# A change to a kernel

A Trainium2 kernel in raw Bass. Each change is traced through the code before it is run; then its result is given, and at the end why.

## The inputs

The reference program's inputs, by name, type and shape:

~~~text
L0_attn_hidden_states: float32 [32, 256, 128]
L0_attn_Wq: float32 [128, 128]
L0_attn_bq: float32 [128]
L0_attn_Wk: float32 [128, 128]
L0_attn_bk: float32 [128]
L0_attn_Wv: float32 [128, 128]
L0_attn_bv: float32 [128]
L0_attn_rel_bias: float32 [32, 16]
L0_ffn_w_up: float32 [512, 128]
L0_ffn_w_down: float32 [128, 512]
L1_attn_w_attn: float32 [128, 384]
L1_attn_b_attn: float32 [384]
L1_attn_w_proj: float32 [128, 128]
L1_attn_b_proj: float32 [128]
L1_ffn_Wr: float32 [128, 8]
L1_ffn_W1: float32 [8, 128, 512]
L1_ffn_b1: float32 [8, 512]
L1_ffn_W2: float32 [8, 512, 128]
L1_ffn_b2: float32 [8, 128]
L2_attn_W_in: float32 [512, 128]
L2_attn_conv_w: float32 [256, 1, 4]
L2_attn_conv_b: float32 [256]
L2_attn_W_x: float32 [96, 256]
L2_attn_W_dt: float32 [256, 64]
L2_attn_b_dt: float32 [256]
L2_attn_log_A: float32 [256, 16]
L2_attn_D_param: float32 [256]
L2_attn_W_out: float32 [128, 256]
L2_attn_ln_w: float32 [128]
L2_attn_ln_b: float32 [128]
L2_ffn_router_weight: float32 [32, 128]
L2_ffn_e_score_bias: float32 [32]
L2_ffn_gate_up_proj: float32 [32, 128, 128]
L2_ffn_down_proj: float32 [32, 128, 64]
L2_ffn_shared_gate_w: float32 [128, 128]
L2_ffn_shared_up_w: float32 [128, 128]
L2_ffn_shared_down_w: float32 [128, 128]
L3_attn_Wz: float32 [128, 128]
L3_attn_bz: float32 [128]
L3_attn_Wh: float32 [128, 128]
L3_attn_bh: float32 [128]
L3_attn_swish_beta: float32 []
L3_attn_ln_gamma: float32 [128]
L3_attn_ln_beta: float32 [128]
L3_ffn_U1: float32 [128, 32]
L3_ffn_V1: float32 [32, 512]
L3_ffn_b1: float32 [512]
L3_ffn_U2: float32 [512, 32]
L3_ffn_V2: float32 [32, 128]
L3_ffn_b2: float32 [128]
~~~

## The kernel

This version passes the check below. Parts that the changes do not touch are left out, as marked.

~~~python
import math
from contextlib import ExitStack
import numpy as np
import concourse.bass as bass
from concourse import mybir
F32 = mybir.dt.float32
BF16 = mybir.dt.bfloat16
HOST_BF16 = mybir.dt.np(BF16)
ALU = mybir.AluOpType
ACT = mybir.ActivationFunctionType
AX = mybir.AxisListType
P = 128
B, S, D = 32, 256, 128
TILES = B * S // P
TB = S // P
H, DH = 16, 8
EPS = 1e-5
def wait(eng, sem, value):
    if not isinstance(value, int) or value > 0:
        eng.wait_ge(sem, value)
def waits(eng, *pairs):
    pairs = [(sem, v if isinstance(v, int) else eng.snap(v)) for sem, v in pairs]
    for sem, v in pairs:
        wait(eng, sem, v)
class Scope:
# ... lines 26 to 28 left out
    def sb(self, name, shape, dt=F32):
        return self.ctx.enter_context(self.nc.sbuf_tensor(f"{self.name}_{name}", shape, dt))
    def ps(self, name, shape, dt=F32):
        return self.ctx.enter_context(self.nc.psum_tensor(f"{self.name}_{name}", shape, dt))
    def sem(self, name):
        self.sems.append(self.nc.alloc_semaphore(name=f"{self.name}_{name}"))
        return self.sems[-1]
# ... lines 36 to 42 left out
        sc = Scope(nc, ctx, name)
        tmp, dif, var, nvar = (sc.sb(n, [P, TILES]) for n in ("tmp", "dif", "var", "nvar"))
        step, var_ready, root_ready = sc.sem("step"), sc.sem("var_ready"), sc.sem("root_ready")
# ... lines 46 to 85 left out
def pipeline(eng, step, n, lead, unroll=2, back=0, peel=1):
    def static(g):
        step(g, g % unroll, lambda off: 0 <= g + off < n)
    start = peel + back + (n - lead - back - peel) % unroll
    rounds = (n - lead - start) // unroll
    for g in range(-lead, start):
        static(g)
    with eng.Fori(0, rounds) as i:
        for k in range(unroll):
            step(i * unroll + (start + k), (start + k) % unroll, lambda off: True)
    for g in range(n - lead, n + back):
        static(g)
G = 4
GT = G * P
GROUPS = TILES // G
def attention(nc, res, name, w, causal):
    x, mean, rstd, stats = res["x"], res["mean"], res["rstd"], res["stats"]
    scale = 1.0 / math.sqrt(DH)
# ... lines 104 to 107 left out
    with ExitStack() as ctx:
        sc = Scope(nc, ctx, name)
# ... lines 110 to 162 left out
        with nc.Block() as block:
# ... lines 164 to 178 left out
                def step(b, k, a, x_, m, c, p):
                    if m:
                        kb = (k + 1) % BUF
                        wait(sp, s["mrow_ready"], b + 2)
                        sp.dma_start(Qp[kb][MROW:MROW + 3, :, :], mrow[kb % 2][:, :]).then_inc(s["mpacked"], 16)
                    if a:
                        kb = (k + 3) % BUF
                        wait(sp, s["split_done"], b + 4)
                        sp.dma_start(packing.rearrange("i c e h q -> (e h) (i c) q"),
                                     parts[:].rearrange("p i (c q) -> p (i c) q", c=2)).then_inc(s["written"], 16)
                        wait(sp, s["written"], 16 * (b + 4))
                        row = [[H * S, DH], [1, H * S]]
                        for j in range(3):
                            r = slice(j * 3 * DH, (j + 1) * 3 * DH)
                            sp.dma_start(Qp[kb][r], bass.AP(packing.tensor, 0, [[2 * PART, 3], *row]))\
                                .then_inc(s["packed"], 16)
                            sp.dma_start(Kp[kb][r], bass.AP(packing.tensor, (2 * j + 1) * PART, [[0, 3], *row]))\
                                .then_inc(s["packed"], 16)
# ... lines 197 to 210 left out
                def step(b, k, a, x_, m, c, p):
                    if not a:
                        return
                    bb = b + 3
                    wait(g, s["written"], 16 * bb)
                    wait(g, s["first_part"], bb + 1)
                    for out, name in ((rest[:], "seq"), (parts[:, 1, :], "seq")):
                        nc.gpsimd.tensor_tensor(out, qk32[:], parts[:, 0, :], ALU.subtract).then_inc(s[name], 1)
                    wait(g, s["seq"], 2 * bb + 2)
                    wait(g, s["packed"], 6 * 16 * bb)
                    wait(g, s["pv_done"], 16 * b)
                    nc.gpsimd.tensor_tensor(parts[:, 2, :], rest[:], parts[:, 1, :], ALU.subtract)\
                        .then_inc(s["split_done"], 1)
                run_steps(g, step)
            @block.scalar
            def _(act):
# ... lines 227 to 234 left out
                def split(bb):
# ... lines 236 to 243 left out
                    nc.scalar.activation(parts[:, 0], qk32[:], ACT.Copy).then_inc(s["first_part"], 1)
                def evac(b, c):
                    wait(act, s["pv_done"], 16 * b + 4 * c + 4)
                    wait(act, s["ot_mm"], 4 * b + c - 1)
                    nc.scalar.activation(osb[c % 2][:], O[c % 2][:, 0:S], ACT.Copy).then_inc(s["o_ev"], 1)
                def step(b, k, a, x_, m, c, p):
                    for j in range(8):
                        if m and j == 3:
                            wait(act, s["mt_mm"], b + 2)
                            wait(act, s["mpacked"], 16 * b)
                            nc.scalar.activation(mrow[(k + 1) % 2][:], mps[0:NPART * H, :], ACT.Copy).then_inc(s["mrow_ready"], 1)
                        if causal and p and j == 4:
                            wait(act, s["yt_mm"], b)
                            nc.scalar.activation(yT[:], TURN[:, 0:S], ACT.Copy).then_inc(s["yt_ev"], 1)
                        if c:
                            for h in (2 * j, 2 * j + 1):
                                wait(act, s["se_mm"], 16 * b + h + 1)
                                wait(act, s["pv_done"], 16 * b + h + 1 - NP)
                                nc.scalar.activation(Pr[h % NP][:, 0:K0Q + K1Q], Se[h % 2][:, 0:K0Q + K1Q],
                                                     ACT.Exp).then_inc(s["exp_done"], 1)
# ... lines 264 to 273 left out
            def _(v):
# ... lines 275 to 316 left out
                def step(b, k, a, x_, m, c, p):
                    if a:
                        bb = b + 3
                        wait(v, s["xn_used"], bb - 1)
                        for t in range(TB):
                            nc.vector.tensor_scalar(xn[(k + 3) % 2][:, t], x[:, TB * bb + t],
                                                    mean[:, bass.ds(TB * bb + t, 1)],
                                                    rstd[:, bass.ds(TB * bb + t, 1)],
                                                    ALU.subtract, ALU.mult).then_inc(s["xn_ready"], 1)
# ... lines 326 to 364 left out
            def _(pe):
# ... lines 366 to 385 left out
                def scores(b, k, h):
                    wait(pe, s["exp_done"], 16 * b + h - 1)
                    Q, K, out = Qp[k], Kp[k], Se[h % 2]
# ... lines 389 to 423 left out
                def claim(use, b):
                    at = order.index(use)
                    for n, u in enumerate(order):
                        off, sem, times = uses[u]
                        done = b + off + (1 if n < at else 0)
                        ahead = 1 if u == "R" else 0
                        if isinstance(b, int):
                            wait(pe, s[sem], times * max(0, min(done, B)) + ahead)
                        elif n == (at - 1) % len(order) or (use == "T" and u == "V"):
                            wait(pe, s[sem], times * done + ahead)
                def step(b, k, a, x_, m, c, p):
# ... lines 435 to 438 left out
                    for j in range(8):
# ... lines 440 to 483 left out
                        if a and j == 0:
                            wait(pe, s["xn_ready"], 2 * bb + 2)
# ... lines 486 to 511 left out
class BiasSetup:
    def __init__(self, nc, sc, w, bmax, bexp, BAND, banks):
        self.nc, self.w, self.bmax, self.bexp, self.BAND = nc, w, bmax, bexp, BAND
        self.NPART, self.N = NPART, N = 3, 512
# ... lines 516 to 523 left out
        (self.loaded, self.made, self.got, self.seq, self.stored, self.placed, self.crows_stored) = (
            sc.sem("bias_" + n) for n in "loaded made got seq stored placed crows_stored".split())
        self.LP = [bank[0:H, :] for bank in banks]
    def load(self, sp):
        sp.dma_start(self.rel[:], self.w["rel"]).then_inc(self.loaded, 16)
        sp.dma_start(self.hot[:], self.w["hot"]).then_inc(self.loaded, 16)
    def place(self, sp):
        NPART, N, lparts = self.NPART, self.N, self.lparts
# ... lines 532 to 542 left out
    def look_up(self, pe):
        pe.wait_ge(self.loaded, 32)
# ... lines 545 to 548 left out
        N, line, lrest, lparts, seq = self.N, self.line, self.lrest, self.lparts, self.seq
# ... lines 550 to 566 left out
def attention_constants():
    bf = HOST_BF16
# ... lines 569 to 584 left out
def normed(nc, v, res, out, g, rstd, inc):
    for t in range(G):
        nc.vector.tensor_scalar(out[:, t], res["x"][:, G * g + t], res["mean"][:, bass.ds(G * g + t, 1)],
                                rstd[:, bass.ds(G * g + t, 1)], ALU.subtract, ALU.mult).then_inc(inc, 1)
# ... lines 589 to 591 left out
def ternary_ffn(nc, res, name, w):
    x, ident = res["x"], res["ident"]
    C = 4
    norm_factors(nc, res, name + "n", then="rms")
    with ExitStack() as ctx:
        sc = Scope(nc, ctx, name)
# ... lines 598 to 607 left out
        U = [sc.ps(f"U{i}", [P, GT]) for i in range(3)]
        OUT = [sc.ps(f"OUT{i}", [P, G, D]) for i in range(2)]
        SS = sc.ps("SS", [P, 512])
        xn_ready, xn_used, xt_ready, up_mm, gelu, sq_done, ss_mm, ms_ready, rms_ready, inv_ready, down_mm, added, half_ready, summed = (
            sc.sem(n) for n in "xn_ready xn_used xt_ready up_mm gelu sq_done ss_mm ms_ready rms_ready inv_ready down_mm added half_ready summed".split())
# ... lines 613 to 644 left out
            def step(g, k, on):
                if on(1):
                    wait(q, summed, 2 * g)
                    for c in range(C):
                        h = hT[(k + 1) % 2][:, c]
                        wait(q, gelu, C * (g + 1) + c + 1)
                        nc.gpsimd.tensor_tensor(sq[(k + 1) % 2][:, c], h, h, ALU.mult).then_inc(sq_done, 1)
                if on(0):
                    wait(q, ms_ready, g + 1)
                    nc.gpsimd.tensor_tensor(rms[:], ms[:], half[:], ALU.pow).then_inc(rms_ready, 1)
            pipeline(q, step, GROUPS, 2)
        @block.scalar
        def _(act):
            def step(g, k, on):
                if on(2):
                    wait(act, xn_used, g + 3)
                    wait(act, up_mm, C * (g + 1))
                    nc.scalar.activation(xnT[k][:], T[:], ACT.Copy).then_inc(xt_ready, 1)
                if on(1):
                    wait(act, sq_done, C * g)
                    wait(act, down_mm, g)
                    for c in range(C):
                        n = C * (g + 1) + c
                        wait(act, up_mm, n + 1)
                        nc.scalar.activation(hT[(k + 1) % 2][:, c], U[(C * (k + 1) + c) % 2][:],
                                             ACT.Gelu).then_inc(gelu, 1)
            pipeline(act, step, GROUPS, 2)
        @block.tensor
        def _(pe):
            def step(g, k, on):
                if on(2):
                    wait(pe, xn_ready, G * (g + 3))
# ... lines 677 to 701 left out
def quantize(nc, res, name, w, wu, wd):
    with ExitStack() as ctx:
# ... lines 704 to 708 left out
        loaded, summed, spread, seq = (tmp.sem(n) for n in "loaded summed spread seq".split())
# ... lines 710 to 712 left out
        def _(sp):
            sp.dma_start(wu[:], w["up"]).then_inc(loaded, 16)
            sp.dma_start(wd[:], w["down"]).then_inc(loaded, 16)
        @block.scalar
        def _(act):
            act.wait_ge(loaded, 32)
# ... lines 719 to 748 left out
def lowrank_ffn(nc, res, name, w, out):
    x, ident = res["x"], res["ident"]
    C, R = 4, 32
    norm_factors(nc, res, name + "n")
    with ExitStack() as ctx:
        sc = Scope(nc, ctx, name)
# ... lines 755 to 766 left out
        U = [sc.ps(f"U{i}", [P, GT]) for i in range(3)]
        OUT = sc.ps("OUT", [P, G, D])
        loaded, xn_ready, xn_used, xt_ready, p_mm, p_ready, up_mm, gelu, q_mm, q_ready, out_mm, added, stored = (
            sc.sem(n) for n in "loaded xn_ready xn_used xt_ready p_mm p_ready up_mm gelu q_mm q_ready out_mm added stored".split())
# ... lines 771 to 773 left out
        def _(sp):
            for dst, n in loads:
                sp.dma_start(dst[:], w[n]).then_inc(loaded, 16)
# ... lines 777 to 780 left out
            sp.wait_ge(stored, GROUPS * 16)
        @block.vector
        def _(v):
            def step(g, k, on):
                if on(1):
                    wait(v, p_mm, g + 2)
                    wait(v, up_mm, C * (g + 1))
                    nc.vector.tensor_copy(pT[:], PP[:]).then_inc(p_ready, 1)
                if on(0):
                    wait(v, q_mm, g + 1)
                    wait(v, out_mm, g)
                    nc.vector.tensor_copy(qT[:], QQ[:]).then_inc(q_ready, 1)
                if on(3):
                    wait(v, xn_used, g + 2)
                    normed(nc, v, res, xn[(k + 1) % 2], g + 3, res["rstd"], xn_ready)
                if on(0):
                    wait(v, out_mm, g + 1)
                    xs = x[:, bass.ds(G * g, G), :]
                    nc.vector.tensor_tensor(xs, xs, OUT[:], ALU.add).then_inc(added, 1)
            pipeline(v, step, GROUPS, 3)
        @block.scalar
        def _(act):
            act.wait_ge(loaded, 16 * len(loads))
            def step(g, k, on):
                if on(2):
                    wait(act, xn_used, g + 3)
                    wait(act, p_mm, g + 2)
                    nc.scalar.activation(xnT[:], T[:], ACT.Copy).then_inc(xt_ready, 1)
                if on(1):
                    wait(act, q_mm, g)
                    for c in range(C):
                        n = C * (g + 1) + c
                        wait(act, up_mm, n + 1)
                        nc.scalar.activation(hT[(k + 1) % 2][:, c], U[c % 2][:], ACT.Gelu_apprx_tanh,
                                             bias=b1[:, c:c + 1]).then_inc(gelu, 1)
            pipeline(act, step, GROUPS, 2)
        @block.tensor
        def _(pe):
            pe.wait_ge(loaded, 16 * len(loads))
            def step(g, k, on):
# ... lines 821 to 824 left out
                if on(2):
                    wait(pe, xn_ready, G * (g + 3))
# ... lines 827 to 851 left out
def min_gru(nc, res, name, w):
    x, ident = res["x"], res["ident"]
    NB = GT // S
    norm_factors(nc, res, name + "n")
    with ExitStack() as ctx:
        sc = Scope(nc, ctx, name)
# ... lines 858 to 873 left out
        (loaded, nb, xn_ready, xn_used, xt_ready, z_mm, h_mm, gates, swished, seq, y_ready, turned, vseq, ve_ready, root_ready,
         yn_ready, yg_ready, added) = (sc.sem(n) for n in names)
# ... lines 876 to 878 left out
        def _(sp):
            for dst, n in loads:
                sp.dma_start(dst[:], w[n]).then_inc(loaded, 16)
        @block.scalar
        def _(act):
            act.wait_ge(nb, 2)
            def step(g, k, on):
                if on(2):
                    wait(act, xn_used, g + 3)
                    wait(act, h_mm, g + 2)
                    nc.scalar.activation(xnT[:], T[:], ACT.Copy).then_inc(xt_ready, 1)
                if on(1):
                    wait(act, seq, 3 * (g + 1) + 3)
                    nc.scalar.activation(sg[:], h[:], ACT.Sigmoid, scale=swish[:]).then_inc(swished, 1)
                if on(2):
                    wait(act, z_mm, g + 3)
                    wait(act, y_ready, g + 1)
                    nc.scalar.activation(keep[k][:], Z[k][:], ACT.Sigmoid, bias=nbz[:], scale=-1.0).then_inc(gates, 1)
                    nc.scalar.activation(gate[k][:], Z[k][:], ACT.Sigmoid, bias=bz[:]).then_inc(gates, 1)
# ... lines 898 to 901 left out
            def step(g, k, on):
                if on(0):
                    wait(q, ve_ready, g + 1)
                    nc.gpsimd.tensor_tensor(root[:], ve[:], power[:], ALU.pow).then_inc(root_ready, 1)
                    wait(q, yn_ready, G * (g + 1))
                    nc.gpsimd.tensor_tensor(yg[:], yn[:], gamma[:], ALU.mult).then_inc(yg_ready, 1)
                    wait(q, yg_ready, 2 * g + 1)
                    nc.gpsimd.tensor_tensor(yg[:], yg[:], beta[:], ALU.add).then_inc(yg_ready, 1)
            pipeline(q, step, GROUPS, 2)
        @block.vector
        def _(v):
            nc.vector.memset(power[:], -0.5).then_inc(nb, 1)
            v.wait_ge(loaded, 16 * len(loads))
# ... lines 915 to 959 left out
        def _(pe):
            pe.wait_ge(loaded, 16 * len(loads))
            def step(g, k, on):
                if on(2):
                    wait(pe, xn_ready, G * (g + 3))
                    wait(pe, xt_ready, g + 2)
                    for t in range(G):
                        last = nc.tensor.transpose(T[:, t * P:t * P + P], xn[k][:, t], ident[:])
                    last.then_inc(xn_used, 1)
                    wait(pe, xt_ready, g + 3)
                    wait(pe, gates, 2 * (g + 1))
                    nc.tensor.matmul(Z[k][:], wz[:], xnT[:], start=True, stop=True).then_inc(z_mm, 1)
                    wait(pe, seq, 3 * g + 2)
                    nc.tensor.matmul(HH[k][:], wh[:], xnT[:], start=True, stop=True).then_inc(h_mm, 1)
                if on(1):
                    wait(pe, y_ready, g + 2)
                    wait(pe, yn_ready, G * g)
                    for t in range(G):
                        last = nc.tensor.transpose(Y[(k + 1) % 2][:, t], yT[(k + 1) % 2][:, t * P:t * P + P], ident[:])
                    last.then_inc(turned, 1)
            pipeline(pe, step, GROUPS, 2)
def expert_choice(nc, res, name, w):
    x, ident = res["x"], res["ident"]
    E, C = 8, 4
    K = 2 * TILES * P // E
    norm_factors(nc, res, name + "n")
    with ExitStack() as outer:
# ... lines 987 to 990 left out
        big = so.sem("big")
# ... lines 992 to 994 left out
        with ExitStack() as ctx:
# ... lines 996 to 1003 left out
            U = [sc.ps(f"U{i}", [P, GT]) for i in range(3)]
            OUT = [sc.ps(f"OUT{i}", [P, G, D]) for i in range(2)]
            xn_ready, xn_used, xt_ready, up_mm, gelu, down_mm, added, bsplit, bias_ready = (
                sc.sem(n) for n in "xn_ready xn_used xt_ready up_mm gelu down_mm added bsplit bias_ready".split())
# ... lines 1008 to 1028 left out
                def step(g, j, e, more, nxt):
                    n = g * E + e
                    if e == 2 and more:
                        norm_group(g + 1)
                    wait(v, down_mm, n + 1)
                    wait(v, added, n * G)
                    for t in range(G):
                        xs = x[:, g * G + t]
                        nc.vector.scalar_tensor_tensor(out=xs, in0=OUT[e % 2][:, t],
                                                       scalar=wts[:, g * G + t, e:e + 1], in1=xs,
                                                       op0=ALU.mult, op1=ALU.add).then_inc(added, 1)
                    if e == E - 1:
                        wait(v, added, n * G + G)
                        row_stats(nc, res, g)
                by_group(v, step, GROUPS, E)
            @block.scalar
            def _(act):
                def evac(g, j):
                    wait(act, xn_used, g + 1)
                    wait(act, up_mm, g * (E * C) - E * C)
                    nc.scalar.activation(xnT[j][:], T[:], ACT.Copy).then_inc(xt_ready, 1)
# ... lines 1050 to 1058 left out
                def step(g, j, e, more, nxt):
                    if e == 2 and more:
                        evac(g + 1, 1 - j)
                    if nxt:
                        gelus(nxt[0], nxt[2])
                by_group(act, step, GROUPS, E)
            @block.tensor
            def _(pe):
                def turn(g):
                    wait(pe, xn_ready, g * G + G)
# ... lines 1069 to 1083 left out
                def step(g, j, e, more, nxt):
                    n = g * E + e
                    if e == 2 and more:
                        turn(g + 1)
                    if nxt:
                        up(*nxt)
                    wait(pe, gelu, n * C + C)
                    wait(pe, added, n * G - G)
                    nc.tensor.matmul(OUT[e % 2][:], onesb[:], b2p[:, e:e + 1].to_broadcast([3, G, P]),
                                     start=True, stop=False)
                    for t in range(G):
                        for c in range(C):
                            last = nc.tensor.matmul(OUT[e % 2][:, t], hT[e % 2][:, c, t * P:t * P + P], w2[:, e, c],
                                                    start=False, stop=(t == G - 1 and c == C - 1))
                    last.then_inc(down_mm, 1)
# ... lines 1099 to 1111 left out
def router_scores(nc, res, so, name, w, wts, E, loads):
    x, ident = res["x"], res["ident"]
    with ExitStack() as ctx:
        sc = Scope(nc, ctx, name + "r")
# ... lines 1116 to 1120 left out
        LG = [sc.ps(f"LG{i}", [P, 512]) for i in range(2)]
        loaded, xn_ready, xn_used, xt_ready, lg_mm, copied, seq, exped = (
            sc.sem(n) for n in "loaded xn_ready xn_used xt_ready lg_mm copied seq exped".split())
        block = ctx.enter_context(nc.Block())
        @block.sync
        def _(sp):
            sp.dma_start(wr[:], w["wr"]).then_inc(loaded, 16)
            loads(sp)
        @block.scalar
        def _(act):
            def step(g, k, on):
                if on(1):
                    wait(act, xn_used, g + 2)
                    wait(act, lg_mm, g)
                    nc.scalar.activation(xnT[(k + 1) % 2][:], T[(k + 1) % 2][:], ACT.Copy).then_inc(xt_ready, 1)
            pipeline(act, step, GROUPS, 2)
            act.wait_ge(seq, 2)
            nc.scalar.activation(wts[:], wts[:], ACT.Exp).then_inc(exped, 1)
        @block.tensor
        def _(pe):
            pe.wait_ge(loaded, 16)
            def step(g, k, on):
                if on(1):
                    wait(pe, xn_ready, G * (g + 2))
                    wait(pe, xt_ready, g)
                    for t in range(G):
                        last = nc.tensor.transpose(T[(k + 1) % 2][:, t * P:t * P + P], xn[(k + 1) % 2][:, t], ident[:])
                    last.then_inc(xn_used, 1)
                if on(0):
                    wait(pe, xt_ready, g + 1)
                    wait(pe, copied, g - 1)
                    for t in range(G):
                        last = nc.tensor.matmul(LG[k][:, t * E:t * E + E], xnT[k][:, t * P:t * P + P], wr[:],
                                                start=True, stop=True)
                    last.then_inc(lg_mm, 1)
            pipeline(pe, step, GROUPS, 2)
        @block.vector
        def _(v):
            def step(g, k, on):
                if on(2):
                    wait(v, xn_used, g + 1)
                    normed(nc, v, res, xn[k], g + 2, res["rstd"], xn_ready)
                if on(0):
                    wait(v, lg_mm, g + 1)
                    nc.vector.tensor_copy(wts[:, bass.ds(g * G, G), :],
                                          LG[k][:, 0:G * E].rearrange("p (t e) -> p t e", t=G)).then_inc(copied, 1)
            pipeline(v, step, GROUPS, 2)
            v.wait_ge(copied, GROUPS)
# ... lines 1169 to 1178 left out
def choose(nc, res, name, w, wts, E, K):
    BL = TILES * E // P
    U32 = mybir.dt.uint32
    with ExitStack() as ctx:
        sc = Scope(nc, ctx, name + "c")
        same, before = sc.sb("same", [P, P]), sc.sb("before", [P, P])
# ... lines 1185 to 1188 left out
        TT, CT, BT = sc.ps("TT", [P, BL, P]), sc.ps("CT", [P, 512]), sc.ps("BT", [P, BL, P])
        loaded, turned, seq, counted, total, off_mm, chosen, back = (
            sc.sem(n) for n in "loaded turned seq counted total off_mm chosen back".split())
# ... lines 1192 to 1195 left out
        def _(sp):
            sp.dma_start(same[:], w["same"]).then_inc(loaded, 16)
            sp.dma_start(before[:], w["before"]).then_inc(loaded, 16)
        @block.tensor
        def _(pe):
# ... lines 1201 to 1204 left out
            pe.wait_ge(loaded, 32)
# ... lines 1206 to 1214 left out
            last.then_inc(back, 1)
        @block.vector
        def _(v):
# ... lines 1218 to 1254 left out
            v.wait_ge(back, 1)
# ... lines 1256 to 1259 left out
    before = same & (r[:, None] < r[None, :])
    return {"same": same.astype(np.float32), "before": before.astype(np.float32)}
def routed_experts(nc, res, name, w):
    x, ident = res["x"], res["ident"]
    E, PAIRS, TOP = 32, 16, 6
    NQ = PAIRS + 1
    norm_factors(nc, res, name + "n")
    with ExitStack() as ctx:
        sc = Scope(nc, ctx, name)
        wg, wu, wd = (sc.sb(n, [P, NQ, P]) for n in ("wg", "wu", "wd"))
        wr, bias, fresh = sc.sb("wr", [P, E]), sc.sb("bias", [P, G, E]), sc.sb("fresh", [P, G, E])
        sel = sc.sb("sel", [3 * E, PAIRS, P], BF16)
# ... lines 1272 to 1283 left out
        GB = [sc.ps(f"GB{i}", [P, GT]) for i in range(2)]
        UB = [sc.ps(f"UB{i}", [P, GT]) for i in range(2)]
        CB, M0 = sc.ps("CB", [P, GT]), sc.ps("M0", [P, GT])
        OUT = [sc.ps(f"OUT{i}", [P, G, D]) for i in range(2)]
        names = ("loaded weights zeroed xn_ready xn_used xt_ready lg_mm rseq exp_in exped comb_ready ct_mm ct_read cseq c_ready "
                 "g_mm u_mm silu mseq mul_done down_mm added").split()
        s = {n: sc.sem(n) for n in names}
        block = ctx.enter_context(nc.Block())
        loads = [(wr, "wr"), (bias, "bias"), (fresh, "fresh"), (sel, "sel")]
        NR = 16
        @block.sync
        def _(sp):
            for dst, n in loads:
                sp.dma_start(dst[:], w[n]).then_inc(s["loaded"], 16)
# ... lines 1298 to 1300 left out
        def _(v):
            nc.vector.memset(zero[:], 0.0).then_inc(s["zeroed"], 1)
            v.wait_ge(s["loaded"], 16 * len(loads))
# ... lines 1304 to 1309 left out
            def norm_group(b):
                wait(v, s["xn_used"], b)
                normed(nc, v, res, xn, b, res["rstd"], s["xn_ready"])
# ... lines 1313 to 1351 left out
            def finish(g, j):
                wait(v, s["down_mm"], g * NQ + NQ)
                xs = x[:, bass.ds(g * G, G), :]
# ... lines 1355 to 1360 left out
            def step(g, j, q, more, nxt):
                n, k = g * NQ + q, (j + q) % 2
                if more:
                    if q == 0:
                        norm_group(g + 1)
                    if q in (4, 6, 8, 10):
                        (router_a, router_b, router_c, router_d)[q // 2 - 2](g + 1)
                wait(v, s["silu"], n + 1)
                wait(v, s["u_mm"], n + 1)
                wait(v, s["down_mm"], n - 1)
                if q < PAIRS:
                    nc.vector.tensor_tensor(sg[k][:], sg[k][:], UB[k][:], ALU.mult).then_inc(s["mseq"], 1)
                    wait(v, s["mseq"], g * PAIRS + (q + 1))
                    nc.vector.tensor_tensor(hm[k][:], sg[k][:], CB[:], ALU.mult).then_inc(s["mul_done"], 1)
                else:
                    nc.vector.tensor_tensor(hm[k][:], sg[k][:], UB[k][:], ALU.mult).then_inc(s["mul_done"], 1)
                if q == 1 and not (isinstance(g, int) and g == 0):
                    finish(g - 1, 1 - j)
            by_group(v, step, GROUPS, NQ)
            finish(GROUPS - 1, (GROUPS - 1) % 2)
        @block.gpsimd
        def _(pool):
# ... lines 1383 to 1393 left out
            def step(g, j, q, more, nxt):
                if q == 12 and more:
                    split(g + 1, 1 - j)
            by_group(pool, step, GROUPS, NQ)
        @block.scalar
        def _(act):
            def evac(b, j):
                wait(act, s["xn_used"], b + 1)
                wait(act, s["u_mm"], b * NQ - NQ)
                nc.scalar.activation(xnT[j][:], M0[:], ACT.Copy).then_inc(s["xt_ready"], 1)
            def exps(b):
                wait(act, s["exp_in"], b + 1)
                nc.scalar.activation(e[:], e[:], ACT.Exp).then_inc(s["exped"], 1)
            def weights(b, j):
# ... lines 1408 to 1410 left out
                nc.scalar.activation(cf[:], M0[0:3 * E, :], ACT.Copy).then_inc(s["ct_read"], 1)
                nc.scalar.activation(cb[j][:], M0[0:3 * E, :], ACT.Copy).then_inc(s["ct_read"], 1)
# ... lines 1413 to 1421 left out
            def step(g, j, q, more, nxt):
                if more:
                    if q == 1:
                        evac(g + 1, 1 - j)
                    if q == 5:
                        exps(g + 1)
                    if q == 11:
                        weights(g + 1, 1 - j)
                if nxt:
                    silus(*nxt)
            by_group(act, step, GROUPS, NQ)
        @block.tensor
        def _(pe):
            pe.wait_ge(s["loaded"], 16 * len(loads))
            pe.wait_ge(s["zeroed"], 1)
            def turn(b):
                wait(pe, s["xn_ready"], b * G + G)
# ... lines 1439 to 1455 left out
            def up(g, j, q):
# ... lines 1457 to 1461 left out
                if q < PAIRS:
# ... lines 1463 to 1465 left out
                    last = nc.tensor.matmul(CB[:], sel[:, q], cb[j][:], start=True, stop=True)
# ... lines 1467 to 1491 left out
            by_group(pe, step, GROUPS, NQ)
def routed_constants():
    sel = np.zeros((96, 16, P), HOST_BF16)
    for r in range(96):
        q, half = (r % 32) // 2, (r % 32) % 2
        sel[r, q, 64 * half:64 * half + 64] = 1.0
    fresh = np.ones((P, G, 32), np.float32)
    fresh[:, :, 0] = 0.0
    return {"sel": sel, "fresh": fresh}
def state_space(nc, res, name, w):
    x, ident = res["x"], res["ident"]
    NB, N, CH = GT // S, 16, 2
    norm_factors(nc, res, name + "n", then="norm")
    with ExitStack() as ctx:
        sc = Scope(nc, ctx, name)
        win, cw, wk = sc.sb("win", [P, 4, P]), sc.sb("cw", [P, 4, CH * P]), sc.sb("wk", [P, 4, CH * P])
        wdl, wbc, wdt, wout = (sc.sb(n, [P, CH, P]) for n in ("wdl", "wbc", "wdt", "wout"))
        cbias, bdt, dpar = (sc.sb(n, [P, CH]) for n in ("cbias", "bdt", "dpar"))
        lnw, lnb = sc.sb("lnw", [P, 1]), sc.sb("lnb", [P, 1])
        la, A = sc.sb("la", [P, CH, N]), sc.sb("A", [P, CH, N])
        sel = sc.sb("sel", [P, 2 * N, P], BF16)
        PADW = S + 3
        xn = sc.sb("xn", [P, G, D])
        xnp = sc.sb("xnp", [P, NB, PADW])
        u = [sc.sb(f"u{i}", [P, CH, GT]) for i in range(2)]
        sz = [sc.sb(f"sz{i}", [P, CH, GT]) for i in range(2)]
        dtA = [sc.sb(f"dtA{i}", [P, CH, GT]) for i in range(2)]
        dtu = [sc.sb(f"dtu{i}", [P, CH, GT]) for i in range(2)]
        et = sc.sb("et", [P, CH, GT])
        dtl, bf, br = sc.sb("dtl", [P, GT]), sc.sb("bf", [P, GT]), sc.sb("br", [P, GT])
# ... lines 1522 to 1528 stand in the diff
        hc = [[sc.sb(f"hc{i}{c}", [P, GT]) for c in range(CH)] for i in range(Q)]
# ... lines 1530 to 1539 stand in the diff
        loads = [(win, "win"), (cw, "cw"), (wdl, "wdl"), (wbc, "wbc"), (wdt, "wdt"), (wout, "wout"), (cbias, "cbias"),
# ... lines 1541 to 1550 stand in the diff
                wait(pool, s["m_read"], U * b + 5)
                wait(pool, s["mulB"], 2 * (N * (b - 1) + 11))
                lo, hi = slice(32, 64), slice(64, 96)
                nc.gpsimd.tensor_tensor(br[hi], bf[hi], bc[j][hi], ALU.subtract).then_inc(s["pseq"], 1)
                nc.gpsimd.tensor_tensor(b2[hi], bf[hi], bc[j][hi], ALU.subtract).then_inc(s["pseq"], 1)
                wait(pool, s["pseq"], 2 * b + 2)
                nc.gpsimd.tensor_tensor(bc[j][hi], br[hi], b2[hi], ALU.subtract).then_inc(s["bc_ready"], 1)
# ... lines 1558 to 1564 stand in the diff
                        .then_inc(s["mulB"], 1)
            def step(g, k, on):
                for n in range(N):
                    if on(1) and n == 9:
                        split(g + 1, (k + 1) % 2)
                    if n < N - 2 and on(0):
                        mulB(g * N + (n + 2), n + 2, k)
                    if n >= N - 2 and on(1):
                        if n == N - 2:
                            wait(pool, s["dt_ready"], g + 2)
                        mulB(g * N + (n + 2), n + 2 - N, (k + 1) % 2)
            pipeline(pool, step, GROUPS, 1, back=1)
        @block.scalar
        def _(act):
            act.wait_ge(s["loaded"], 16 * len(loads))
            nc.scalar.activation(A[:], la[:], ACT.Exp).then_inc(s["seta"], 1)
            act.wait_ge(s["set_up"], 3)
            def front(g, k, n):
                b, j = g + 1, (k + 1) % 2
                if n == 1:
                    wait(act, s["f_mm"], U * b + 1)
                    nc.scalar.activation(xnp[:, :, 3:PADW], M[0][:].rearrange("p (b s) -> p b s", b=NB), ACT.Identity,
                                         bias=lnb[:], scale=lnw[:]).then_inc(s["m_read"], 1)
                if n == 6:
                    wait(act, s["y_ready"], g)
                    for c in range(CH):
                        wait(act, s["f_mm"], U * b + 2 + c)
                        nc.scalar.activation(u[j][:, c], M[(1 + c) % 2][:], ACT.Silu, bias=cbias[:, c:c + 1])\
                            .then_inc(s["m_read"], 1)
                if n == 7:
                    wait(act, s["f_mm"], U * b + 4)
                    nc.scalar.activation(dtl[:], M[1][:], ACT.Copy).then_inc(s["m_read"], 1)
# ... lines 1597 to 1602 stand in the diff
                    c = n - 9
                    wait(act, s["f_mm"], U * b + 6 + c)
                    wait(act, s["dt_ready"], b)
                    nc.scalar.activation(et[:, c], M[(1 + c) % 2][:], ACT.Exp, bias=bdt[:, c:c + 1])\
                        .then_inc(s["m_read"], 1)
                if n == 13:
                    for c in range(CH):
                        wait(act, s["f_mm"], U * b + 8 + c)
                        nc.scalar.activation(sz[j][:, c], M[(1 + c) % 2][:], ACT.Silu).then_inc(s["m_read"], 1)
                if n == 12:
                    wait(act, s["fseq"], 4 * b + 1)
# ... lines 1614 to 1631 stand in the diff
            pipeline(act, step, GROUPS, 1, back=1)
        @block.vector
        def _(v):
            nc.vector.memset(xnp[:], 0.0).then_inc(s["set_up"], 1)
            v.wait_ge(s["loaded"], 16 * len(loads))
            for c in range(CH):
                for t in range(4):
                    last = nc.vector.tensor_tensor(wk[:, t, c * P:c * P + P], win[:, c], cw[:, t, c * P:c * P + P], ALU.mult)
            last.then_inc(s["set_up"], 1)
            v.wait_ge(s["seta"], 1)
            nc.vector.tensor_scalar(A[:], A[:], -1.0, None, ALU.mult).then_inc(s["set_up"], 1)
            def front(g, k, n):
                b, j = g + 1, (k + 1) % 2
                if n == 0:
                    wait(v, s["f_mm"], U * (b - 1) + 1)
                    normed(nc, v, res, xn, b, res["rstd2"], s["xn_ready"])
                if n == 11:
                    wait(v, s["m_read"], U * b + 7)
                    nc.vector.tensor_scalar(et[:], et[:], 1.0, None, ALU.min).then_inc(s["fseq"], 1)
                if n == 13:
                    wait(v, s["ln_done"], b + 1)
                    nc.vector.tensor_scalar(et[:], et[:], 0.001, 0.001, ALU.add, ALU.max).then_inc(s["fseq"], 1)
                    wait(v, s["fseq"], 4 * b + 2)
                    nc.vector.scalar_tensor_tensor(out=dtu[j][:], in0=et[:], scalar=0.1, in1=u[j][:],
                                                   op0=ALU.min, op1=ALU.mult).then_inc(s["fseq"], 1)
                    nc.vector.tensor_scalar(dtA[j][:], et[:], 0.1, None, ALU.min).then_inc(s["fseq"], 1)
                    wait(v, s["fseq"], 4 * b + 4)
                    nc.vector.memset(dtA[j][:].rearrange("p c (b s) -> p (c b) s", b=NB)[:, :, 0:1], 1e25)\
                        .then_inc(s["dt_ready"], 1)
            def finish(g, k, n):
                xs = x[:, bass.ds(g * G, G), :]
                if n == 0:
                    wait(v, s["y_mm"], g * W2 + W2)
                    wait(v, s["out_mm"], g)
                    for c in range(CH):
                        nc.vector.scalar_tensor_tensor(out=yy[:, c], in0=u[k][:, c], scalar=dpar[:, c:c + 1],
                                                       in1=Y[c][:], op0=ALU.mult, op1=ALU.add).then_inc(s["y_read"], 1)
                if n == 1:
                    wait(v, s["y_read"], g * CH + CH)
                    nc.vector.tensor_tensor(yy[:], yy[:], sz[k][:], ALU.mult).then_inc(s["y_ready"], 1)
                if n == 3:
                    for t in range(G):
                        nc.vector.tensor_scalar(tmp[:, t], x[:, g * G + t], res["mean"][:, bass.ds(g * G + t, 1)],
                                                res["rstd"][:, bass.ds(g * G + t, 1)], ALU.subtract, ALU.mult)\
                            .then_inc(s["oseq"], 1)
                if n == 4:
                    wait(v, s["oseq"], g * 6 + 4)
                    nc.vector.tensor_tensor(xs, xs, tmp[:], ALU.add).then_inc(s["oseq"], 1)
                if n == 15:
                    wait(v, s["out_mm"], g + 1)
                    wait(v, s["oseq"], g * 6 + 5)
                    nc.vector.tensor_tensor(xs, xs, M[1][:].rearrange("p (t d) -> p t d", t=G), ALU.add)\
                        .then_inc(s["oseq"], 1)
                    wait(v, s["oseq"], g * 6 + 6)
                    row_stats(nc, res, g)
            def step(g, k, on):
                if on(0):
                    wait(v, s["dt_ready"], g + 1)
                for n in range(N):
                    m = g * W2 + 2 * n
                    if on(0):
                        for c in range(CH):
# ... lines 1694 to 1700 stand in the diff
                    if on(0):
                        wait(v, s["cc_mm"], g * N + (n + 1))
# ... lines 1703 to 1709 stand in the diff
            pipeline(v, step, GROUPS, 1, back=1)
        @block.tensor
        def _(pe):
            pe.wait_ge(s["set_up"], 2)
            def claim(b, i):
                if i == 1:
                    wait(pe, s["oseq"], 6 * (b - 2))
                wait(pe, s["m_read"], U * b + max(i - 1, 0))
            def front(g, k, n):
                b, j = g + 1, (k + 1) % 2
                if n == 1:
                    wait(pe, s["xn_ready"], G * (b + 1))
                    claim(b, 0)
                    for t in range(G):
                        last = nc.tensor.transpose(M[0][:, t * P:t * P + P], xn[:, t], ident[:])
                    last.then_inc(s["f_mm"], 1)
                if n in (2, 3, 4, 5):
                    c, half = divmod(n - 2, 2)
                    if not half:
                        claim(b, 1 + c)
                        wait(pe, s["m_read"], U * b + 1)
                    out = M[(1 + c) % 2][:].rearrange("p (b s) -> p b s", b=NB)
                    for t in (2 * half, 2 * half + 1):
                        last = nc.tensor.matmul(out, wk[:, t, c * P:c * P + P], xnp[:, :, t:t + S],
                                                start=(t == 0), stop=(t == 3))
                    if half:
                        last.then_inc(s["f_mm"], 1)
                if n in (7, 8):
                    i, wt = ((3, wdl), (4, wbc))[n - 7]
                    wait(pe, s["m_read"], U * b + 3)
                    claim(b, i)
                    for c in range(CH):
                        last = nc.tensor.matmul(M[i % 2][:], wt[:, c], u[j][:, c], start=(c == 0), stop=(c == CH - 1))
                    last.then_inc(s["f_mm"], 1)
                if n in (9, 10):
                    c = n - 9
                    claim(b, 5 + c)
                    nc.tensor.matmul(M[(5 + c) % 2][:], wdt[:, c], dtl[:], start=True, stop=True).then_inc(s["f_mm"], 1)
                if n in (11, 12):
                    c = n - 11
                    claim(b, 7 + c)
# ... lines 1751 to 1773 stand in the diff
                    if on(-1) and n == 14:
                        wait(pe, s["y_ready"], g)
                        if on(1):
                            wait(pe, s["m_read"], U * (g + 1) + 8)
                        for t in range(G):
                            for c in range(CH):
                                last = nc.tensor.matmul(M[1][:, t * P:t * P + P], yy[:, c, t * P:t * P + P],
                                                        wout[:, c], start=(c == 0), stop=(c == CH - 1))
                        last.then_inc(s["out_mm"], 1)
                    if on(0):
                        if n == 0:
                            wait(pe, s["y_read"], CH * g)
                        for c in range(CH):
                            wait(pe, s["mulC"], g * W2 + (2 * n + c + 1))
                            nc.tensor.matmul(Y[c][:], ident[:], hc[n % Q][c][:], start=(n == 0), stop=(n == N - 1))\
                                .then_inc(s["y_mm"], 1)
            pipeline(pe, step, GROUPS, 1, back=1)
def state_constants():
    sel = np.zeros((P, 32, P), HOST_BF16)
    for r in range(96):
        sel[r, r % 32] = 1.0
    return {"bsel": sel}
def load_x(nc, res, x_in):
    x, stats = res["x"], res["stats"]
    rows = x_in.rearrange("b (t p) d -> p (b t) d", p=P)
    step = 8
    with ExitStack() as ctx:
        sc = Scope(nc, ctx, "load")
        loaded = [sc.sem(f"loaded{i}") for i in range(TILES // step)]
        c = sc.sem("c")
        block = ctx.enter_context(nc.Block())
        @block.sync
        def _(sp):
            for i in range(TILES // step):
                sp.dma_start(x[:, i * step:(i + 1) * step], rows[:, i * step:(i + 1) * step]).then_inc(loaded[i], 16)
# ... lines 1809 to 1814 left out
        def _(v):
            nc.vector.memset(res["ones"][:], 1.0)
            for i in range(TILES // step):
                v.wait_ge(loaded[i], 16)
# ... lines 1819 to 1822 left out
        sc = Scope(nc, ctx, "g")
# ... lines 1824 to 1850 left out
def l2_attn(nc, res, a):
    w = {n: a["L2_" + n] for n in "win cw wdl wbc wdt wout cbias bdt dpar lnw lnb la".split()}
    state_space(nc, res, "a4", {**w, "sel": a["c_bsel"]})
def l2_ffn(nc, res, a):
    w = {n: a["L2f_" + n] for n in "wr bias wg wu wd".split()}
    routed_experts(nc, res, "f5", {**w, "sel": a["c_sel"], "fresh": a["c_fresh"]})
# ... lines 1857 to 1923 left out
def kernel(**inputs):
# ... lines 1925 to 1928 left out
    args = {name: nc.dram_tensor(name, v.shape, mybir.dt.from_np(v.dtype), kind="ExternalInput").ap()
            for name, v in arrays.items()}
    out = nc.dram_tensor("out", (B, S, D), F32, kind="ExternalOutput").ap()
# ... lines 1932 to 1934 left out
~~~

## The check

Each version is built for the chip and then run in the instruction-level simulator with its race detector on. The run must end, and the outputs must be finite and agree with the reference within bounds. A version can fail by a data race, a semaphore race, a deadlock, NaN or inf, wrong values, a read of memory that it has not written, or a refusal by the build. The simulator fills memory that was never written with NaN and refuses most reads of bytes that still belong to an earlier tile.

## Change 1, to the kernel above

~~~diff
--- before.py
+++ after.py
@@ -1522,7 +1522,6 @@
         b2 = sc.sb("b2", [P, GT], BF16)
         bc = [sc.sb(f"bc{i}", [P, GT], BF16) for i in range(2)]
         Q = 4
-        dA = [[sc.sb(f"dA{i}{c}", [P, GT]) for c in range(CH)] for i in range(Q)]
         inp = [[sc.sb(f"inp{i}{c}", [P, GT]) for c in range(CH)] for i in range(Q)]
         Bs = [sc.sb(f"Bs{i}", [P, GT]) for i in range(Q)]
         h = [[sc.sb(f"h{i}{c}", [P, GT]) for c in range(CH)] for i in range(2)]
@@ -1530,10 +1529,12 @@
         yy = sc.sb("yy", [P, CH, GT])
         tmp = sc.sb("tmp", [P, G, D])
         Y = [sc.ps(f"Y{c}", [P, GT]) for c in range(CH)]
-        BB = [sc.ps(f"BB{i}", [P, GT]) for i in range(2)]
-        CC = [sc.ps(f"CC{i}", [P, GT]) for i in range(2)]
+        CC = sc.ps("CC", [P, GT])
         M = [sc.ps(f"M{i}", [P, GT]) for i in range(2)]
-        names = ("loaded set_up seta xn_ready f_mm m_read pseq bc_ready fseq ln_done dt_ready bb_mm b_ev cc_mm "
+        R = 3
+        dA = [sc.ps(f"dA{i}", [P, GT]) for i in range(R)]
+        brows = nc.dram_tensor(name + "_brows", [2, N, GT], F32, kind="Internal").ap()
+        names = ("loaded set_up seta xn_ready f_mm m_read pseq bc_ready fseq ln_done dt_ready b_out b_in cc_mm "
                  "dA_done mulB scanned mulC y_mm y_read yseq y_ready out_mm oseq").split()
         s = {n: sc.sem(n) for n in names}
         block = ctx.enter_context(nc.Block())
@@ -1541,10 +1542,26 @@
                  (bdt, "bdt"), (dpar, "dpar"), (lnw, "lnw"), (lnb, "lnb"), (la, "la"), (sel, "sel")]
         U = 9
         W2 = CH * N
+        bank = [u % R for u in range(W2)]
+        back = [u - max(v for v in range(-W2, u) if bank[v % W2] == bank[u]) for u in range(W2)]
         @block.sync
         def _(sp):
             for dst, n in loads:
                 sp.dma_start(dst[:], w[n]).then_inc(s["loaded"], 16)
+            def step(g, k, on):
+                for n in range(N):
+                    if on(1) and n == 9:
+                        wait(sp, s["m_read"], U * (g + 1) + 5)
+                        sp.dma_start(brows[(k + 1) % 2], bf[0:N, :]).then_inc(s["b_out"], 16)
+                    if on(0) if n < N - 3 else on(1):
+                        if n == N - 3:
+                            wait(sp, s["b_out"], 16 * (g + 2))
+                        kk, nn = (k, n + 3) if n < N - 3 else ((k + 1) % 2, n + 3 - N)
+                        m = g * N + (n + 3)
+                        wait(sp, s["mulB"], 2 * (m + 1 - Q))
+                        sp.dma_start(Bs[nn % Q][:], bass.AP(brows.tensor, (kk * N + nn) * GT, [[0, P], [1, GT]]))\
+                            .then_inc(s["b_in"], 16)
+            pipeline(sp, step, GROUPS, 1, back=1)
         @block.gpsimd
         def _(pool):
             def split(b, j):
@@ -1558,7 +1575,7 @@
                 nc.gpsimd.tensor_tensor(bc[j][lo], bf[lo], bc[j][lo], ALU.subtract).then_inc(s["bc_ready"], 1)
                 wait(pool, s["bc_ready"], 2 * b + 2)
             def mulB(m, n, k):
-                wait(pool, s["b_ev"], m + 1)
+                wait(pool, s["b_in"], 16 * (m + 1))
                 for c in range(CH):
                     wait(pool, s["scanned"], 2 * m + (c + 1 - 2 * Q))
                     nc.gpsimd.tensor_tensor(inp[n % Q][c][:], dtu[k][:, c], Bs[n % Q][:], ALU.mult)\
@@ -1597,6 +1614,7 @@
                 if n == 8:
                     wait(act, s["f_mm"], U * b + 5)
                     wait(act, s["bc_ready"], 2 * b)
+                    wait(act, s["b_out"], 16 * b)
                     nc.scalar.activation(bf[:], M[0][:], ACT.Copy)
                     nc.scalar.activation(bc[j][:], M[0][:], ACT.Copy).then_inc(s["m_read"], 1)
                 if n in (9, 10):
@@ -1614,18 +1632,14 @@
                     nc.scalar.activation(et[:], et[:], ACT.Ln, bias=1.0).then_inc(s["ln_done"], 1)
             def step(g, k, on):
                 for n in range(N):
-                    if on(0) if n < N - 2 else on(1):
-                        m = g * N + (n + 2)
-                        wait(act, s["bb_mm"], m + 1)
-                        wait(act, s["mulB"], 2 * (m + 1 - Q))
-                        nc.scalar.activation(Bs[(n + 2) % Q][:], BB[n % 2][:], ACT.Copy).then_inc(s["b_ev"], 1)
                     if on(0) if n < N - 1 else on(1):
                         kk, nn = (k, n + 1) if n < N - 1 else ((k + 1) % 2, 0)
                         if nn == 0:
                             wait(act, s["dt_ready"], g + 2)
                         for c in range(CH):
-                            wait(act, s["scanned"], g * W2 + (2 * (n + 1 - Q) + c + 1))
-                            nc.scalar.activation(dA[nn % Q][c][:], dtA[kk][:, c], ACT.Exp, scale=A[:, c, nn:nn + 1])\
+                            un = 2 * nn + c
+                            wait(act, s["scanned"], g * W2 + (2 * (n + 1) + c + 1 - back[un]))
+                            nc.scalar.activation(dA[bank[un]][:], dtA[kk][:, c], ACT.Exp, scale=A[:, c, nn:nn + 1])\
                                 .then_inc(s["dA_done"], 1)
                     if on(1):
                         front(g, k, n)
@@ -1694,7 +1708,7 @@
                             wait(v, s["mulB"], m + (c + 1))
                             wait(v, s["dA_done"], m + (c + 1))
                             wait(v, s["mulC"], m + (c - 3))
-                            nc.vector.tensor_tensor_scan(h[n % 2][c][:], dA[n % Q][c][:], inp[n % Q][c][:], 0.0,
+                            nc.vector.tensor_tensor_scan(h[n % 2][c][:], dA[bank[2 * n + c]][:], inp[n % Q][c][:], 0.0,
                                                          ALU.mult, ALU.add).then_inc(s["scanned"], 1)
                     if on(-1):
                         finish(g - 1, (k + 1) % 2, n)
@@ -1703,7 +1717,7 @@
                         for c in range(CH):
                             wait(v, s["scanned"], m + (c + 1))
                             wait(v, s["y_mm"], m + (c + 1 - 2 * Q))
-                            nc.vector.tensor_tensor(hc[n % Q][c][:], h[n % 2][c][:], CC[n % 2][:], ALU.mult)\
+                            nc.vector.tensor_tensor(hc[n % Q][c][:], h[n % 2][c][:], CC[:], ALU.mult)\
                                 .then_inc(s["mulC"], 1)
                     if on(1):
                         front(g, k, n)
@@ -1751,23 +1765,15 @@
                     out = M[(7 + c) % 2][:].rearrange("p (b s) -> p b s", b=NB)
                     nc.tensor.matmul(out, win[:, CH + c], xnp[:, :, 3:PADW], start=True, stop=True)\
                         .then_inc(s["f_mm"], 1)
-            def spread_B(m, n, k):
-                wait(pe, s["b_ev"], m - 1)
-                nc.tensor.matmul(BB[n % 2][:], sel[:, n], bc[k][:], start=True, stop=True).then_inc(s["bb_mm"], 1)
             def spread_C(m, n, k):
-                wait(pe, s["mulC"], 2 * (m - 1))
-                nc.tensor.matmul(CC[n % 2][:], sel[:, N + n], bc[k][:], start=True, stop=True).then_inc(s["cc_mm"], 1)
+                wait(pe, s["mulC"], 2 * m)
+                nc.tensor.matmul(CC[:], sel[:, N + n], bc[k][:], start=True, stop=True).then_inc(s["cc_mm"], 1)
             def step(g, k, on):
                 for n in range(N):
-                    if on(0) and n < N - 3:
-                        spread_B(g * N + (n + 3), n + 3, k)
-                    if on(1) and n >= N - 3:
-                        if n == N - 3:
-                            wait(pe, s["bc_ready"], 2 * g + 4)
-                        spread_B(g * N + (n + 3), n + 3 - N, (k + 1) % 2)
                     if on(0) and n < N - 1:
                         spread_C(g * N + (n + 1), n + 1, k)
                     if on(1) and n == N - 1:
+                        wait(pe, s["bc_ready"], 2 * g + 4)
                         spread_C(g * N + N, 0, (k + 1) % 2)
                     if on(1):
                         front(g, k, n)
~~~

### Trace

1. The hunks, in order.
 - Buffers, first hunk: the SBUF tiles `dA[Q][CH]` go (8 x 2 KiB per partition).
 - Buffers, second hunk: PSUM `BB` (2 banks) goes and `CC` shrinks to one bank. `dA` becomes three PSUM tiles, and a DRAM scratch `brows` [2, 16, 512] appears. Semaphores `bb_mm`, `b_ev` become `b_out`, `b_in`.
 - SP hunk: `bank` and `back` tables, and a `step` that stores `bf[0:N]` to `brows` and loads broadcast rows into `Bs`.
 - Pool: `mulB` waits on `b_in`. ACT `n == 8`: a new wait on `b_out`.
 - ACT `step`: the B evacuation is removed, and `dA` goes to PSUM banks with a wait from `back`.
 - DVE: the scan reads `dA[bank[..]]`, and mulC reads `CC[:]`.
 - PE: `spread_B` is removed, `spread_C` waits `mulC` 2m, and the `bc_ready` wait moves before the first `spread_C`.

2. PSUM space. `[P, GT]` fp32 is 512 x 4 = 2048 bytes, one bank. Y 2, CC 1, M 2, dA 3 total 8 banks, which is exactly the 8 available. SBUF falls by 16 KiB. Nothing is refused for space.

3. The tables. W2 = 32 and `bank[u] = u % 3`, so bank[29] = 2, bank[30] = 0, bank[31] = 1.
 - For u = 0 the last earlier unit in bank 0 is v = -2, so back = 2.
 - For u = 1 it is v = -1 (bank[31] = 1), so back = 2.
 - For u = 2 it is v = -3, so back = 5. Every later u has back = 3.
 The comprehension's `u` does not leak over the tile list `u`, and `back=1` in `pipeline` is a keyword, so the list does not interfere.

4. Is a dA bank overwritten before its scan? ACT waits `g * W2 + (2 * (n + 1) + c + 1 - back[un])` on `scanned`.
 - g = -1, n = 15: c = 0 gives -1 and c = 1 gives 0, so no wait; the banks are unused.
 - g = 0, n = 0: un = 2 gives -2; un = 3 gives 1, so unit 0 has been scanned, and it held bank 0.
 - g = 5, n = 15: un = 0 gives 160 + 33 - 2 = 191, so unit 190 has been scanned; 190 - 160 = 30, bank 0.
 The reading side waits `dA_done` m + (c + 1). Order holds both ways, so ACT writes and DVE reads never share a bank at once.

5. Operands. ACT writes fp32 to PSUM. The scan takes `dA` from PSUM and `inp` from SBUF, so one PSUM tensor input. mulC takes `h` from SBUF and `CC` from PSUM. Pool touches only `dtu`, `Bs` and `inp`, all in SBUF. All are legal by the Trainium skill's PSUM page.

6. Single CC bank. `spread_C(m)` waits `mulC` 2*m, which is both multiplies of index m-1, the bank's previous reader. At g = -1, n = 15 it is `spread_C(0, ...)` with wait 0. DVE waits `cc_mm` g*N + n + 1 before reading. The order is closed.
 The removed `spread_B` carried the `bc_ready` wait; `wait(pe, s["bc_ready"], 2 * g + 4)` now precedes the new group's first `spread_C`, and later ones follow on the same engine.

7. Can the shorter queues deadlock? ACT at step n needs the scan of (n, c = 0) for unit 2(n+1)+1. That scan needs dA(n), which ACT issued at step n-1 before its `front`.
 PE at step n needs mulC of n, which needs CC(n) from PE step n-1.
 - n = 8: ACT front needs `f_mm` U*b+5 from PE front 8, which needs mulC 8, which needs scan 8 and dA(8) from ACT step 7. No cycle.
 - n = 11 to 13: DVE front 11 needs `m_read` U*b+7 from ACT front 10. ACT front 12 needs `fseq` from DVE front 11. DVE front 13 needs `ln_done` from ACT front 12. Each points backwards in n or to an earlier place in the same step.
 - n = 15: `dt_ready` g+2 comes from DVE front 13.
 No cycle appears.

8. B values. `sel[r, r % 32] = 1` over 96 rows, with the splits in `bf[lo]` and `bf[hi]` taken against `bc`, shows that three bf16 parts of one fp32 row were summed. `bf[0:N]` holds that row whole if `wbc` repeats its columns per block of 32, which the split implies. The values agree with the old `BB`.

9. `bf` and the store. SP waits `m_read` U*(g+1)+5, which the second ACT copy increments after the `bf` copy; ACT is in order. ACT's next overwrite waits `b_out` 16*b, meaning b stores for groups 0..b-1. Only one store is outstanding at that point, because SP waits `b_out` 16*(g+2) at n = 13. `b_out` is sound, and the first loads of a group follow a completed store.

10. `b_in`: how many loads share it in flight? SP waits only `wait(sp, s["mulB"], 2 * (m + 1 - Q))` before each load, then `.then_inc(s["b_in"], 16)`.
 - g = -1: n = 13, 14, 15 give m = 0, 1, 2, with values -6, -4, -2, so no wait.
 - g = 0, n = 0: m = 3, value 0, so no wait.
 Four loads go out back to back on one semaphore, into Bs[0] to Bs[3]. In a middle trip, load m needs only mulB of m-4, so m-3 to m may all be in flight.

11. Does Pool's wait tell which load landed? `wait(pool, s["b_in"], 16 * (m + 1))` for m = 0 asks for 16. Loads 0 and 1 are both in flight and both add to `b_in`.
 The Trainium skill's page on DMA says that completion is not FIFO per issuing engine, and that two DMAs in flight sharing one semaphore let a wait for 16(k+1) pass before DMA k has landed. Each load here spans 128 partitions, so up to 16 DMA engines finish independently. The value 16 can be reached with part of load 1's increments while part of load 0 is missing.
 Does another line order them? SP never waits on `b_in`. The `mulB` waits cover only the buffer's previous reader, four back. No line closes it.

12. Contrast within the kernel: `load_x` gives each of its loads of `x` its own semaphore, `loaded[i]`, where each is waited on singly. The sets such as `loaded` wait for the full total. `b_in` does neither.
 The consequence is that Pool's `tensor_tensor(inp..., dtu..., Bs[n % Q])` reads Bs[0] without proof that load 0 has landed.

13. Remaining: the reuse of `brows[(k + 1) % 2]` against loads of two groups earlier also rests on `mulB`, and through it on `b_in`. It is weakened by the same fault but lies several loads behind.

14. Weighing. Banks, the dA rotation, CC, `b_out` and the waits around the engines hold. The fault met first is at Pool's first `mulB`, g = -1, n = 14, where the wait for `b_in` 16 can be met by increments of different loads. The missing order exists on every schedule, since nothing separates the loads. The unordered read of `Bs` follows from it, so the forecast is a semaphore race on `b_in`, with a data race on `Bs` as the less likely report.

Verdict before the run: it fails with a semaphore race (chance of passing: 10 in 100).

### Result

The version failed with a semaphore race.

~~~text
SemaphoreRace: Pool (I-15787) waits for semaphore $112 a4_b_in >= 16, which can be met by SP (I-15416) (incremented it to 16) and also by SP (I-15419) (incremented it to 64): on hardware the wait may pass after either.
~~~

## Trying a fix

Steps 10 and 11 found this: Pool's wait for `a4_b_in` >= 16 is the first `mulB`, and SP's increments to 16 and 64 belong to loads 0 and 3. A repair needs one semaphore per `Bs` slot, because `mulB` already separates two loads of one slot.

~~~diff
--- before.py
+++ after.py
@@ -1535,5 +1535,5 @@
         dA = [sc.ps(f"dA{i}", [P, GT]) for i in range(R)]
         brows = nc.dram_tensor(name + "_brows", [2, N, GT], F32, kind="Internal").ap()
-        names = ("loaded set_up seta xn_ready f_mm m_read pseq bc_ready fseq ln_done dt_ready b_out b_in cc_mm "
+        names = ("loaded set_up seta xn_ready f_mm m_read pseq bc_ready fseq ln_done dt_ready b_out b_in0 b_in1 b_in2 b_in3 cc_mm "
                  "dA_done mulB scanned mulC y_mm y_read yseq y_ready out_mm oseq").split()
         s = {n: sc.sem(n) for n in names}
@@ -1561,5 +1561,5 @@
                         wait(sp, s["mulB"], 2 * (m + 1 - Q))
                         sp.dma_start(Bs[nn % Q][:], bass.AP(brows.tensor, (kk * N + nn) * GT, [[0, P], [1, GT]]))\
-                            .then_inc(s["b_in"], 16)
+                            .then_inc(s[f"b_in{nn % Q}"], 16)
             pipeline(sp, step, GROUPS, 1, back=1)
         @block.gpsimd
@@ -1576,5 +1576,5 @@
                 wait(pool, s["bc_ready"], 2 * b + 2)
             def mulB(m, n, k):
-                wait(pool, s["b_in"], 16 * (m + 1))
+                wait(pool, s[f"b_in{n % Q}"], 4 * m + 4 * (Q - n % Q))
                 for c in range(CH):
                     wait(pool, s["scanned"], 2 * m + (c + 1 - 2 * Q))
~~~

Load m now adds 16 to its slot's semaphore. Pool asks for 4 * (m - n % Q + Q), that is 16 for m = 0 to 3 and 32 for m = 4. Load m + 4 follows that wait through `mulB`, so no later increment can meet it. The reuse of `brows` becomes ordered the same way. Three more semaphores are needed. The main risk is a fault elsewhere in the change that the first one hid, though the traced counts hold. Chance of passing: 87 in 100.

The patched version passed the check.

The run confirms that per-slot counts end the race and, in the simulator, that no other fault stops the version; the patched version was not run on a chip. The patch cures the fault, and four loads may still overlap; it gives up nothing of the change but three more semaphores. "A repair needs one semaphore per `Bs` slot" is too strong: SP could also wait for each load before the next, at the cost of that overlap.

## Why change 1 failed

The deciding rule comes from the DMA page of the Trainium skill: loads in flight complete in no fixed order, so a partial total on a shared semaphore does not name the load that landed. Before the change ACT filled `Bs` in order, and each copy raised `b_ev` on its own completion, so a count of m + 1 did name the copy.

A chip would be harmed: Pool could multiply a partly landed `Bs`. The DMA page reports such stale partitions on trn2; this kernel was not run there.

The trace in hindsight. The forecast before the first run was right. The counts of step 10 and the argument of step 11, which decided it, hold.

Three steps are worded too broadly. Step 10 says that SP waits only for `mulB` before each load, though a group's first load also waits for `b_out`, as step 9 has it. Step 5 says that Pool touches only `dtu`, `Bs` and `inp`, which holds for `mulB`, while `split` also uses `bf`, `bc`, `br` and `b2`, all in SBUF too. Step 7 says that ACT at step n needs the scan of (n, c = 0) for unit 2(n+1)+1, but at n = 15 that unit is `un` = 1 with `back` 2, so ACT needs the scan of (15, c = 1); its `dA` was issued at step 14, so there is still no cycle. The tables in step 3, the waits 191, 1 and -2 in step 4, the 8 banks in step 2 and the `mulB` values in step 10 all recount.

Step 8 rested on a guess about the columns of `wbc`, which are not printed. The patched version keeps `bf[0:N]`, the three `dA` banks, the single `CC` and the `b_out` waits, so the check settles those doubts in the simulator only. The weakened `brows` reuse of step 13 is gone there, since `mulB` now rests on per-slot counts.

To carry over. When a change streams DMA loads through several slots on one semaphore, count how many loads the issuer's waits allow in flight; if more than one, a wait for a partial total does not say which load landed, so give each slot its own semaphore and see that the slot's next load is ordered after the wait for the last one. Waiting for the total of all the loads issued so far, with the next load ordered after that wait, is also sound; waiting for each load before issuing the next is the form of this that gives up the overlap.
